# A change to a kernel

A Trainium2 kernel in raw Bass. Each change is traced through the code before it is run; then its result is given, and at the end why.

## The inputs

From the reference program:

~~~python
kernel_name = 'mk_seq_postln_d1_jaxref_r8_d602ba'
_drawn_inputs = setup_inputs
def setup_inputs(seed: int=0):
    np.random.seed(seed)
    _w = jnp.asarray
    def _L0_attn_setup():
        import jax, jax.numpy as jnp
        import numpy as np
        DIM = 128
        N_HEADS = 16
        B, T = (2, 256)
        key = jax.random.key(seed)
        ks = jax.random.split(key, 9)
        s = 1.0 / np.sqrt(DIM)
        return {'x': jax.random.normal(ks[0], (B, T, DIM), dtype=jnp.float32), 'Wq': jax.random.normal(ks[1], (DIM, DIM), dtype=jnp.float32) * s, 'bq': jnp.zeros((DIM,), dtype=jnp.float32), 'Wk': jax.random.normal(ks[2], (DIM, DIM), dtype=jnp.float32) * s, 'bk': jnp.zeros((DIM,), dtype=jnp.float32), 'Wv': jax.random.normal(ks[3], (DIM, DIM), dtype=jnp.float32) * s, 'bv': jnp.zeros((DIM,), dtype=jnp.float32), 'Wo': jax.random.normal(ks[4], (DIM, DIM), dtype=jnp.float32) * s, 'bo': jnp.zeros((DIM,), dtype=jnp.float32)}
    _L0_attn_in = _L0_attn_setup()
    def _L0_ffn_setup():
        import jax, jax.numpy as jnp
        import numpy as np
        B, S, D, E, F = (2, 128, 128, 14, 256)
        key = jax.random.key(seed)
        k0, k1, k2, k3 = jax.random.split(key, 4)
        h = jax.random.normal(k0, (B, S, D), jnp.float32)
        gate_w = jax.random.normal(k1, (E, D), jnp.float32) * 0.02
        w1 = jax.random.normal(k2, (E, D, F), jnp.float32) * (1.0 / np.sqrt(D).astype(np.float32))
        b1 = jnp.zeros((E, F), jnp.float32)
        w2 = jax.random.normal(k3, (E, F, D), jnp.float32) * (1.0 / np.sqrt(F).astype(np.float32))
        b2 = jnp.zeros((E, D), jnp.float32)
        return {'h': h, 'gate_w': gate_w, 'w1': w1, 'b1': b1, 'w2': w2, 'b2': b2}
    _L0_ffn_in = _L0_ffn_setup()
    _d = {'L0_attn_x': _L0_attn_in['x'], 'L0_attn_Wq': _L0_attn_in['Wq'], 'L0_attn_bq': _L0_attn_in['bq'], 'L0_attn_Wk': _L0_attn_in['Wk'], 'L0_attn_bk': _L0_attn_in['bk'], 'L0_attn_Wv': _L0_attn_in['Wv'], 'L0_attn_bv': _L0_attn_in['bv'], 'L0_attn_Wo': _L0_attn_in['Wo'], 'L0_attn_bo': _L0_attn_in['bo'], 'L0_ffn_gate_w': _L0_ffn_in['gate_w'], 'L0_ffn_w1': _L0_ffn_in['w1'], 'L0_ffn_b1': _L0_ffn_in['b1'], 'L0_ffn_w2': _L0_ffn_in['w2'], 'L0_ffn_b2': _L0_ffn_in['b2']}
    _x0 = _d['L0_attn_x']
    _d['L0_attn_x'] = jax.random.normal(jax.random.fold_in(jax.random.key(seed), 1), (8, 512, 128), dtype=_x0.dtype)
    del _x0
    return _d
def setup_inputs(seed=0):
    import zlib
    import numpy as np
    out = dict(_drawn_inputs(seed))
    spreads = {'L0_attn_bq': (0.0, 0.63),
     'L0_attn_bk': (0.0, 0.8),
     'L0_attn_bv': (0.0, 0.1),
     'L0_attn_bo': (0.0, 0.1),
     'L0_ffn_b1': (0.0, 0.348),
     'L0_ffn_b2': (0.0, 0.1)}
    factors = {}
    for name, (base, spread) in spreads.items():
        noise = np.random.default_rng([zlib.crc32(name.encode()), seed]).standard_normal(out[name].shape)
        drawn = base * np.exp(spread * noise) if base else spread * noise
        out[name] = jnp.asarray(drawn.astype(out[name].dtype))
    for name, factor in factors.items():
        out[name] = (out[name] * factor).astype(out[name].dtype)
    return out
~~~

## The kernel

This version passes the check below. Parts that the changes do not touch are left out, as marked.

~~~python
from contextlib import ExitStack
import concourse.bass as bass
from concourse import mybir
ALU = mybir.AluOpType
ACT = mybir.ActivationFunctionType
AX = mybir.AxisListType
F32 = mybir.dt.float32
F32R = mybir.dt.float32r
BF16 = mybir.dt.bfloat16
I32 = mybir.dt.int32
U32 = mybir.dt.uint32
def post_ln_attention_moe(nc, x, xT, WqT, bq, WkT, bk, WvT, bv, WoT, bo, gateT, w1, b1T, w2, b2, out):
    B, T, D = x.shape
    P = 128
    H = 16
    HD = D // H
    NQ = T // P
    NG = H // 4
    E, _, F = w1.shape
    FC = F // P
    NTOK = B * T
    TILES = NTOK // P
    TOPK = 2
    REG = NTOK + P
    ROW = D + 4
# ... lines 26 to 28 left out
    RING = 4
# ... lines 30 to 37 left out
    FULL = 32
# ... lines 39 to 44 left out
    NBANK = 10
    NUNIT = 5
    EB = NQ * E
    with ExitStack() as ctx:
# ... lines 49 to 63 left out
        DG = D + E
# ... lines 65 to 73 left out
        PER = NQ * TOPK * D
        side = sb("side", [P, 3 * PER])
        part = {n: side[:, T // 2 * at:T // 2 * (at + 1)].bitcast(BF16)
                for at, n in enumerate(("q_1", "q_2", "q_3", "k_1", "k_2", "k_3"))}
# ... lines 78 to 82 left out
        vst = sb("vst", [P, NQ, H, 48])
        nmax = sb("nmax", [P, NG, 16])
        nmrows = sb("nmrows", [P, 2, 32], BF16)
        probs = sb("probs", [P, 2, 2, 5 * T])
# ... lines 87 to 89 left out
        o_sb = sb("o_sb", [P, TB, 32])
# ... lines 91 to 100 left out
        x1s = [[sb(f"x1_{parity}_{choice}", [P, NQ, ROW]) for choice in ("first", "second")]
               for parity in ("even", "odd")]
        xr = sb("xr", [P, TILES * D])
# ... lines 104 to 110 left out
        rank = sb("rank", [P, NQ, E])
# ... lines 112 to 149 left out
        def fin_o(q):
            home = vst[:].rearrange("p i h w -> p (i h w)") if q < 3 else \
                side[:] if q < KNOWN else experts[:].rearrange("p e f -> p (e f)")
            at = (q % 3) * PER
# ... lines 154 to 164 left out
        psum = ctx.enter_context(nc.psum_tensor("psum", [P, 8, T], F32))
        ps_s = psum[:, 0:4, :].rearrange("p (s k) t -> p s k t", s=2)
        ps_t = psum[:, 4:6, :]
        ps_o = psum[:, 6, :]
        ps_m = psum[:, 7, :]
        S = {n: sem(n) for n in """
# ... lines 171 to 178 left out
            stats_ready aggr_ready vpe_ready rstd_ready moff_link moff_ready x1_ready x1_ids x1b_ready xr_copied
# ... lines 180 to 185 left out
        ITEMS = ("ot", "q", "k", "va", "vb", "on", "woa", "wob", "rk")
        filled = {n: sem(n + "_filled") for n in ITEMS if n not in ("ot", "on")}
        drained = {n: sem(n + "_drained") for n in ITEMS if n not in ("q", "k")}
        xs_loaded = [sem(f"xs_loaded_{r}") for r in range(STEP)]
        scattered = [sem(f"scattered_{parity}") for parity in ("even", "odd")]
        y_scattered = [sem(f"y_scattered_{r}") for r in range(STEP)]
# ... lines 192 to 234 stand in the diff
            return LINKS_POOL * min(b, KNOWN) + 2 * max(b - KNOWN, 0)
        def closing(b):
            return b == B - 1
        def last_group(b, c):
            return closing(b) and c == NG - 1
        def ahead(b, c, n):
            return b + (c + n) // NG, (c + n) % NG
        def owner(b, c, item):
# ... lines 243 to 262 stand in the diff
                body(b, b % 2)
        def multiply(eng, c):
            first = HD * (c - 1)
            eng.tensor_tensor(o_sb[:, :, first:first + 2 * HD].rearrange("p n (two d) -> p n two d", two=2),
                              ov[:].rearrange("p n (two w) -> p n two w", two=2)[:, :, :, 0:HD],
                              rz[:].unsqueeze(3).to_broadcast([P, TB, 2, HD]), ALU.mult).then_inc(S["o_ready"], 1)
        def lookup(engine, row, top, j):
            at = j if j < FULL else j - FULL
            _, found = nc.values_load_multi_w_load_instructions(
                tile_ei[j >= FULL][row:row + 1, at:at + LOOK], engines=(engine,), min_val=0, max_val=top,
# ... lines 273 to 283 left out
        def late(engine, j, n):
            first = j - lags(engine, j)[n]
# ... lines 286 to 306 left out
        def tile_live(j, count=NT):
            return 0 <= j < count
        def seg(g, j):
            h = g % 2
            at = {0: h * T, 1: 2 * T + h * T, 3: 2 * T + h * T + 3 * P, 2: 4 * T + h * 2 * P}[j]
            return at, T - P * j
        def pad_rows(eng, engine, first, end):
            eng.wait_ge(S["free_known"], 1)
            _, rows = nc.values_load_multi_w_load_instructions(
# ... lines 316 to 321 left out
        def _(sp):
# ... lines 323 to 350 left out
            def load_stacks(b, c, odd):
                if b == 0 and c == 0:
                    return
                if not (b == 0):
                    sp.wait_ge(S["st_filled"], (b - 1) * NBANK * NG + (c + 1) * NBANK)
# ... lines 356 to 363 left out
            def send_maxima(b, c):
                _, oc, n = owner(b, c, "m")
                sp.wait_ge(S["m_turned"], n + 1)
                if live(b):
                    sp.wait_ge(S["st_filled"], (b * NG + c) * NBANK + 1)
# ... lines 369 to 371 left out
            def store_part(b, name, n, odd):
# ... lines 373 to 378 left out
                first = 4 * HD if b == 0 else 0
                sp.dma_start(rows[first:P], part[f"{name}_{n}"][first:P, :].unsqueeze(1).to_broadcast(
                    [P - first, rows.shape[1], T])).then_inc(S[name + "_stored"], 16)
            def store_parts(b, name, odd):
                if name == "q" or not (b == 1):
                    for cc in range(NG):
                        taken = b if name == "q" else b - 1
                        if cc == 0:
                            taken = taken - 1
                        if not (taken == 0):
# ... lines 389 to 394 stand in the diff
                        found = lookup(mybir.EngineType.SP, 1, DUMP, j)
                    if j >= STEP:
                        sp.wait_ge(y_scattered[j % STEP], 16 * (j // STEP))
                    sp.dma_start(xs[:, j % STEP, :], xs_dram[bass.ds(found[(j - first) % LOOK], P), :]
                                 ).then_inc(xs_loaded[j % STEP], 16)
            def body(b, odd):
                for c in range(NG):
                    nb, ncg = ahead(b, c, 3)
                    if live(nb):
# ... lines 404 to 406 left out
                    if live(owner(b, c, "m")[0]):
# ... lines 408 to 423 left out
                    if c == 3 and live(b + 2):
                        store_parts(b + 2, "k", odd)
                    if c == 1 and live(b) and live(b + 1):
                        sp.wait_ge(filled["vb"], b + 1)
                        sp.dma_start(xTv_sb[:], xT[bass.ds(b + 1, 1)].rearrange("b d t -> (b d) t")
                                     ).then_inc(S["xTv_loaded"], 16)
                    if c == 2 and live(b):
                        if not (b == 0):
                            sp.wait_ge(S["xbo_ready"], b)
                        sp.dma_start(xb[:, :, 0:D], x[bass.ds(b, 1)].rearrange("b (i p) d -> p (b i) d", p=P)
                                     ).then_inc(S["x_loaded"], 16)
                    if c == 0 and b == B:
                        sp.wait_ge(S["tables_ready"], 1)
# ... lines 437 to 446 stand in the diff
            batches(body)
            load_tiles(STEP, STEP + OUT_FIRST)
# ... lines 449 to 467 left out
            sp.wait_ge(S["pv_filled"], NG * B)
# ... lines 469 to 486 left out
        def _(pool):
# ... lines 488 to 545 left out
            def positions(b, odd):
                pool.wait_ge(drained["rk"], b + 1)
                link, n = S["place_link"], placed_by(b)
                pool.tensor_tensor(placed[:], hot[:], rank[:].unsqueeze(1).to_broadcast([P, TOPK, NQ, E]), ALU.mult
                                   ).then_inc(link, 1)
                pool.wait_ge(link, n + 1)
                pool.tensor_tensor(placed[:, :, :, 0:7], placed[:, :, :, 0:7], placed[:, :, :, 7:E], ALU.add
                                   ).then_inc(link, 1)
                pool.wait_ge(link, n + 2)
                pool.tensor_tensor(placed[:, :, :, 0:3], placed[:, :, :, 0:3], placed[:, :, :, 3:6], ALU.add
                                   ).then_inc(link, 1)
                pool.wait_ge(link, n + 3)
                pool.tensor_tensor(placed[:, :, :, 0:1], placed[:, :, :, 0:1], placed[:, :, :, 1:2], ALU.add
                                   ).then_inc(link, 1)
                pool.tensor_tensor(placed[:, :, :, 2:3], placed[:, :, :, 2:3], placed[:, :, :, 6:7], ALU.add
                                   ).then_inc(link, 1)
                pool.wait_ge(link, n + 5)
                pool.tensor_tensor(posf[:].unsqueeze(3), placed[:, :, :, 0:1], placed[:, :, :, 2:3], ALU.add
                                   ).then_inc(link, 1)
                pool.wait_ge(link, n + LINKS_POOL)
                if not (b < 2):
                    pool.wait_ge(scattered[odd], (b - odd) * (NQ * TOPK * 8))
# ... lines 568 to 584 stand in the diff
                                    (4, pr[:, 2 * T:4 * T].rearrange("p (n t) -> p n t", t=T)[:, :, 3 * P:4 * P]),
                                    (5, pr[:, 4 * T:5 * T].rearrange("p (n t) -> p n t", t=2 * P)[:, :, 0:P])):
                                pool.wait_ge(S["exp_done"], n + 5 * p + upto)
                                pool.affine_select(out=view, in_=view, compare_op=ALU.is_ge, fill=0.0, base=0,
                                                   pattern=[[0, view.shape[1]], [1, P]], channel_multiplier=-1
                                                   ).then_inc(S["masked"], 1)
                            send_rows(b, c, p, odd)
                            if closing(b) and (c, p) == (2, 0):
                                place_ids(b - 1, 1 - odd)
                            if closing(b) and (c, p) in LAST["early"]:
                                send(b - 1, 1 - odd, LAST["early"][c, p])
                            if c == 0 and p == 0 and live(b - 1):
# ... lines 597 to 608 left out
            def scale_output(b, c):
                pairs = (b * NG + c) // 2
                pool.wait_ge(S["rz_ready"], pairs + 1)
                if c == 1 and b > 0:
                    pool.wait_ge(drained["on"], b)
                multiply(pool, c)
            def add_bias(b):
                pool.wait_ge(S["x_loaded"], 16 * (b + 1))
                if not (b == 0):
                    pool.wait_ge(drained["wob"], b)
                else:
                    pool.wait_ge(S["bo_folded"], 1)
                pool.wait_ge(drained["vb"], b + 1)
                pool.tensor_tensor(xbo[:], xb[:], bo_bc[:].unsqueeze(1).to_broadcast([P, NQ, DG]),
                                   ALU.add).then_inc(S["xbo_ready"], 1)
            def place_ids(b, odd):
# ... lines 625 to 628 left out
                for k in range(TOPK):
                    pool.tensor_copy(x1s[odd][k][:, :, D:D + 1].bitcast(I32), slot[:, k, :].unsqueeze(2)
                                     ).then_inc(S["x1_ids"], 1)
                pool.wait_ge(S["x1_ids"], TOPK * (b + 1))
                pool.tensor_scalar(slot[:], slot[:], float(T * TOPK), None, ALU.add).then_inc(S["slot_ready"], 1)
            def send_rows(b, c, p, odd):
# ... lines 635 to 642 stand in the diff
                    pool.wait_ge(S["x1_ids"], TOPK * (b + 1))
                    pool.wait_ge(S["x1b_ready"], b + 1)
                for n in these:
                    k, i = n // NQ, n % NQ
                    pool.indirect_dma_start(
                        xs_dram, bass.IndirectOffsetOnAxis(pos[:, odd, k, i:i + 1], 0), x1s[odd][k][:, i, :], None,
                        bounds_check=DUMP - 1).then_inc(scattered[odd], 16)
            def put_out(first, end):
                for j in range(first, end):
                    u = j % STEP
                    pool.wait_ge(S["y_copied"], j + 1)
                    pool.indirect_dma_start(
                        o_dram, bass.IndirectOffsetOnAxis(xs[:, u, D:D + 1].bitcast(I32), 0), y_sb[:, u, :], None,
# ... lines 656 to 658 left out
            def spread(n):
                these = SPREADS[n]
                at, count = these[0], len(these)
# ... lines 662 to 673 left out
        def _(act):
            def exp_bank(b, c, k):
                n = (b * NG + c) * NBANK + k
                act.wait_ge(S["st_filled"], n + 1)
                if k == 0 and not (b * NG + c < 2):
                    act.wait_ge(S["pv_first"], b * NG + c - 1)
                if k == 2 and not (b * NG + c < 2):
                    act.wait_ge(S["pv_filled"], b * NG + c - 1)
                p, kk = k // 5, k % 5
                act.activation(probs[:, c % 2, p, kk * T:(kk + 1) * T], ps_t[:, k % 2, :], ACT.Exp,
                               scale=SCALE).then_inc(S["exp_done"], 1)
# ... lines 685 to 695 left out
            def keep_values(b, item):
                first = 0 if item == "va" else 2
                halves = ps_m[:, 0:2 * DG].rearrange("p (i w) -> p i w", i=2)
                act.wait_ge(filled[item], b + 1)
# ... lines 700 to 703 left out
                if item == "va" and not (b == 0):
                    act.wait_ge(S["xbo_ready"], b)
                act.activation(xb[:, first:first + 2, D:DG], halves[:, :, D:DG], ACT.Copy
                               ).then_inc(drained[item], 1)
            def layernorm_rows(b, rows, odd):
                if not (b < 2):
                    act.wait_ge(scattered[odd], (b - odd) * (NQ * TOPK * 8))
                    act.wait_ge(S["xr_copied"], 16 * (b - 1))
                act.wait_ge(S["moff_ready"], b + 1)
                for i in rows:
                    act.activation(x1s[odd][0][:, i, 0:D], y[:, i, 0:D], ACT.Identity, bias=moff[:, i:i + 1],
                                   scale=rstd_of(b)[:, i:i + 1]).then_inc(S["x1_ready"], 1)
# ... lines 716 to 736 stand in the diff
                        if b == B and (c, k) == (0, 0):
                            act.wait_ge(S["iota_ready"], 7)
                            act.activation(hT_sb[:, 1, 0:1], tile_no[:], ACT.Gelu)
                        if b == B:
                            for j in TAIL["act"].get((c, k), ()):
# ... lines 742 to 757 left out
            def step(j):
# ... lines 759 to 764 left out
                if tile_live(j):
# ... lines 766 to 768 left out
                    for ch in range(FC):
                        last = act.activation(hT_sb[:, j % RING, P * ch:P * ch + P], psum[:, 2 + j % 2, P * ch:P * ch + P],
                                              ACT.Gelu, bias=expert(j)[:, B1_AT + ch:B1_AT + ch + 1])
                    last.then_inc(S["gelu_done"], 1)
# ... lines 773 to 787 left out
            def scale_rows(q, rows):
                for n in rows:
                    at = xr[:, q * T + P * n:q * T + P * n + P]
# ... lines 791 to 801 left out
        def _(pe):
            def columns(out, stationary, moving, **flags):
                for g in range(4):
                    last = pe.matmul(out[32 * g:32 * g + 32], stationary[:, 32 * g:32 * g + 32], moving,
                                     skip_group_check=True, **flags)
# ... lines 807 to 811 left out
            def score_unit(b, c, u):
# ... lines 813 to 823 left out
                for x in range(2):
                    bank = ps_s[:, (c + u) % 2, x, :]
                    for t, at in UNIT_PARTS[u]:
                        first, w = TWO * t + STRIP * x, TWO * t + STRIP * (x + 1)
# ... lines 828 to 831 left out
                    masked = TWO - STRIP * x
                    t, at = UNIT_PARTS[u][-1]
                    end = at + TWO * (t + 1)
# ... lines 835 to 840 left out
                    for g in range(4):
                        last = pe.matmul(diag_blocks[32 * g:32 * g + 32], bident[:, 0:STRIP],
                                         bmask[:, 0:len(UNIT_PARTS[u]), 0:masked], start=False, stop=True,
                                         skip_group_check=True)
                    last.then_inc(S["s_filled"], 1)
            def score_bank(b, c, k):
                n = (b * NG + c) * NBANK + k
                if k == 0:
                    pe.wait_ge(S["m_rows"], 32 * (b * NG + c + 1))
                if not (n < 2):
                    pe.wait_ge(S["exp_done"], n - 1)
                pair, kk = k // 5, k % 5
                for g in (2 * pair, 2 * pair + 1):
                    for j in range(NQ):
                        at, w = seg(g, j)
                        if at // T == kk:
                            last = columns(ps_t[:, k % 2, at % T:at % T + w],
                                           kst[:, c, g % 2, pair, P * j:P * j + P],
                                           qst[:, c, pair, P * j:T], start=True, stop=True)
                            if last_group(b, c):
# ... lines 861 to 886 stand in the diff
                    pe.wait_ge(S["wq_loaded" if name == "q" else "wk_loaded"], 16)
                pe.wait_ge(S["xT_loaded"], 16 * (b + 1))
                whole_or_columns(b, bank, (wq_sb if name == "q" else wk_sb)[:], xT_sb[:], True
                                 ).then_inc(filled[name], 1)
            def take_off(b, name, n, bank):
# ... lines 892 to 894 left out
                whole_or_columns(b, bank, nident[:], part[f"{name}_{n}"][:], False
                                 ).then_inc(S[name + "_left"], 1)
            def shared(b, c, k, item, odd):
                ob, oc, n = owner(b, c, item)
# ... lines 899 to 904 stand in the diff
                    pe.wait_ge(drained[prev[0]], prev[1])
                if item in ("q", "k"):
                    if item == "k" and b == 0:
                        pe.wait_ge(S["bo_folded"], 1)
                    project(ob, item, ps_m)
                    return
                halves = ps_m[:, 0:2 * DG].rearrange("p (i w) -> p i w", i=2)
                if item in ("va", "vb"):
                    if ob == 0 and item == "va":
                        pe.wait_ge(S["weights_loaded"], 16)
                    pe.wait_ge(S["xTv_loaded"], 16 * (ob + 1))
                    for n in range(2):
                        i = n if item == "va" else n + 2
                        last = columns(halves[:, n, :], xTv_sb[:, P * i:P * i + P], wv_sb[:], start=True, stop=True)
                if item in ("woa", "wob"):
                    if closing(ob) and item == "woa":
                        pe.wait_ge(S["tables_ready"], 1)
                    pe.wait_ge(drained["on"], ob + 1)
                    for n in range(2):
                        i = n if item == "woa" else n + 2
                        last = columns(halves[:, n, :], onT_sb[:, P * i:P * i + P], wo_sb[:], start=True, stop=True)
                if item == "rk":
                    if ob == 0:
                        pe.wait_ge(S["const_ready"], 4)
                    pe.wait_ge(S["hot_ready"], ob + 1)
                    columns(ps_m[:, 0:EB], tri[:], hotb[:].rearrange("p i e -> p (i e)"), start=True, stop=False)
                    for i in range(NQ):
                        behind = NQ - i
                        last = columns(ps_m[:, E * (i + 1):EB + E].rearrange("p (n e) -> p n e", e=E), ones[:],
                                       hotb[:, i:i + 1, :].to_broadcast([P, behind, E]), start=False,
                                       stop=(i == NQ - 1))
                last.then_inc(filled[item], 1)
            def body(b, odd):
                for c in range(NG):
                    sb_, sc_ = ahead(b, c, 2)
                    pb_, pc_ = ahead(b, c, -1)
                    if b == -1 and c == 2:
                        pe.wait_ge(S["st_zeroed"], 2)
                        pe.wait_ge(S["idents_ready"], 2)
# ... lines 944 to 950 stand in the diff
                        if live(b):
                            score_bank(b, c, k)
                        pv_at = PV_LAST if b == B else PV_AT
                        if k in pv_at and live(pb_):
                            pv(pb_, pc_, pv_at[k])
                        if (b, c) == (0, 2) and k in FOLD_AT:
                            fold(FOLD_AT[k])
                        if b == B:
                            for j in TAIL["pe"].get((c, k), ()):
# ... lines 960 to 970 stand in the diff
            def turn_table(n):
                if n == 0:
                    pe.wait_ge(drained["rk"], B - 1)
                    pe.wait_ge(S["first_link"], FIRST_STEPS)
                else:
                    pe.wait_ge(drained["rk"], B)
# ... lines 977 to 982 left out
            def fold(part):
                if part == 0:
                    pe.wait_ge(drained["vb"], 1)
# ... lines 986 to 988 left out
                if part == 1:
                    pe.wait_ge(S["w_turned_out"], 1)
                    pe.wait_ge(S["gate_centred"], 1)
                    for n in range(2):
                        last = pe.matmul(ps_m[:, E * n:E * n + E], turned_w[:, n, :], wv_sb[:, D:DG],
                                         start=True, stop=True)
                    last.then_inc(S["gate_folded"], 1)
# ... lines 996 to 1000 left out
            def step(j):
                first, second = late("pe", j, 0), late("pe", j, 1)
                if tile_live(j):
# ... lines 1004 to 1007 left out
                    else:
                        pe.wait_ge(S["s_reduced"], NUNIT * NG * B)
                        pe.wait_ge(S["experts_loaded"], 16 * 5)
                    pe.transpose(psum[:, j % 2, 0:P], xs[:, r, 0:D], ident[:]).then_inc(S["xsT_filled"], 1)
                if tile_live(first):
                    pe.wait_ge(S["xsT_copied"], first + 1)
                    pe.wait_ge(S["w_copied"], first + 1)
                    if first >= 2:
                        pe.wait_ge(S["gelu_done"], first - 1)
                    for ch in range(FC):
                        last = pe.matmul(psum[:, 2 + first % 2, P * ch:P * ch + P], expert(first)[:, P * ch:P * ch + P],
                                         xsT[:, first % RING, :], start=True, stop=True)
                    last.then_inc(S["h_filled"], 1)
                if tile_live(second):
# ... lines 1022 to 1032 left out
                    for ch in range(FC):
                        last = pe.matmul(y_bank(second), hT_sb[:, second % RING, P * ch:P * ch + P],
# ... lines 1035 to 1037 left out
            def warm_up():
                pe.wait_ge(S["scratch_src"], 4)
                for _ in range(5):
                    pe.matmul(ps_o, filler[:, 0, 0:P], filler[:, 0, 0:T], start=True, stop=True,
                              skip_group_check=True)
# ... lines 1043 to 1062 left out
            for n in (1, 2, 3):
                last = pick("q", n, 1, ps_t[:, 0, :])
# ... lines 1065 to 1095 left out
        def _(dve):
# ... lines 1097 to 1152 left out
            def reduce_unit(b, c, u):
# ... lines 1154 to 1156 left out
                for t, at in UNIT_PARTS[u]:
                    last = dve.tensor_reduce(nmax[:, c, 2 * t:2 * t + 2], ps[:, :, at:at + TWO * (t + 1)], AX.X,
                                             ALU.max, negate=True)
                last.then_inc(S["s_reduced"], 1)
            def normalise(b, c, by_dve):
                pairs = (b * NG + c) // 2
                dve.wait_ge(S["pv_filled"], b * NG + c + 1)
                if not (pairs < 1):
                    dve.wait_ge(S["o_ready"], pairs)
                dve.transpose(ov[:].rearrange("p n w -> p (n w)"), ps_o).then_inc(drained["ot"], 1)
                dve.wait_ge(drained["ot"], pairs + 1)
                halves = ov[:].rearrange("p n (two w) -> p n two w", two=2)
                dve.reciprocal(rz[:].unsqueeze(3), halves[:, :, :, HD:HD + 1]).then_inc(S["rz_ready"], 1)
                if by_dve:
                    dve.wait_ge(S["rz_ready"], pairs + 1)
                    multiply(dve, c)
            def turn_rows(b):
                if not (b == 0):
                    dve.wait_ge(filled["wob"], b)
                dve.wait_ge(S["o_ready"], NG // 2 * (b + 1))
                dve.transpose(onT_sb[:], o_sb[:].rearrange("p n w -> p (n w)")).then_inc(drained["on"], 1)
# ... lines 1178 to 1201 left out
            def last_bias():
                dve.wait_ge(S["x_loaded"], 16 * B)
                dve.wait_ge(drained["wob"], B - 1)
                dve.wait_ge(drained["vb"], B)
                dve.tensor_tensor(xbo[:], xb[:], bo_bc[:].unsqueeze(1).to_broadcast([P, NQ, DG]),
                                  ALU.add).then_inc(S["xbo_ready"], 1)
            def statistics(b, rows):
                dve.wait_ge(drained["woa" if rows[0] == 0 else "wob"], b + 1)
                for i in rows:
                    dve.bn_stats(st[:, i, :], y[:, i, 0:D]).then_inc(S["stats_ready"], 1)
# ... lines 1212 to 1214 left out
                    dve.bn_aggr(mv[:, i, :], st[:, i, :]).then_inc(S["aggr_ready"], 1)
            def shared(b, c, item, odd):
# ... lines 1217 to 1222 stand in the diff
                    halves = ps_m[:, 0:2 * DG].rearrange("p (i w) -> p i w", i=2)
                    dve.wait_ge(filled[item], ob + 1)
                    if item == "woa":
                        dve.wait_ge(S["xbo_ready"], ob + 1)
                        if not (ob == 0):
                            dve.wait_ge(S["lg_link"], ob)
                    dve.tensor_tensor(y[:, first:first + 2, :], halves, xbo[:, first:first + 2, :], ALU.add
                                      ).then_inc(done, 1)
                if item == "rk":
                    dve.wait_ge(filled["rk"], ob + 1)
                    dve.wait_ge(S["top_link"], NTOP * (ob + 1))
                    dve.tensor_tensor(rank[:], ps_m[:, 0:EB].rearrange("p (i e) -> p i e", i=NQ),
                                      nxt[:].unsqueeze(1).to_broadcast([P, NQ, E]), ALU.add
                                      ).then_inc(S["rank_link"], 1)
                    dve.wait_ge(S["rank_link"], ob + 1)
                    dve.tensor_tensor(nxt[:], nxt[:], ps_m[:, EB:EB + E], ALU.add).then_inc(done, 1)
            def logits(b):
                dve.wait_ge(drained["wob"], b + 1)
# ... lines 1241 to 1246 left out
            def top_part(b, part):
                link = S["top_link"]
                if part == 0:
                    dve.wait_ge(drained["woa"], b + 1)
                    dve.wait_ge(drained["wob"], b + 1)
                    for i in range(NQ):
                        dve.max(best[:, b * NQ + i, :], y[:, i, D:DG]).then_inc(link, 1)
                if part == 1:
                    for i in range(NQ):
                        top_wait(b, i + 1)
                        dve.max_index(best_at[:, i, :], best[:, b * NQ + i, :], y[:, i, D:DG]).then_inc(link, 1)
                if part == 2:
                    top_wait(b, 2 * NQ)
                    if not (b == 0):
                        dve.wait_ge(S["place_link"], placed_by(b - 1) + 1)
                    dve.tensor_tensor(hot[:], column[:].unsqueeze(1).to_broadcast([P, TOPK, NQ, E]),
                                      best_at[:, :, 0:TOPK].rearrange("p i k -> p k i").unsqueeze(3).to_broadcast(
                                          [P, TOPK, NQ, E]), ALU.is_equal).then_inc(link, 1)
                if part == 3:
                    top_wait(b, NTOP)
                    dve.tensor_tensor(hotb[:], hot[:, 0], hot[:, 1], ALU.add).then_inc(S["hot_ready"], 1)
                if part == 4 and b == B - 1:
                    dve.wait_ge(S["lg_link"], B)
                    dve.tensor_tensor(top_v[:], best[:, :, 0:TOPK], rstd[:].unsqueeze(2).to_broadcast([P, TILES, TOPK]),
                                      ALU.mult).then_inc(link, 1)
                    top_wait(b, NTOP + 1)
                    every = lgm[:].rearrange("p (t e) -> p t e", e=E)
                    dve.tensor_tensor(every, every, top_v[:, :, 0:1].to_broadcast([P, TILES, E]),
                                      ALU.subtract).then_inc(link, 1)
                    dve.tensor_tensor(dm[:], top_v[:, :, 1], top_v[:, :, 0], ALU.subtract).then_inc(link, 1)
            def counts():
                return dve.tensor_tensor(tabs[:, 0, :], nxt[:], reg0[:], ALU.subtract)
            def tiles(table, last_part):
# ... lines 1280 to 1347 left out
            def step(j):
# ... lines 1349 to 1352 left out
                if tile_live(y_of) and (j < TAIL_STEPS["dve"] or y_of >= TAIL_STEPS["dve"] - ADD_LAG):
                    if y_of == 0:
                        dve.wait_ge(S["pv_filled"], NG * B - 1)
# ... lines 1356 to 1358 left out
                if tile_live(j):
# ... lines 1360 to 1363 left out
                    if j == WR // 2:
                        dve.wait_ge(S["st_filled"], NBANK * NG * B)
# ... lines 1366 to 1380 left out
            def rank_part(b, part, odd):
                link, n = S["place_link"], placed_by(b)
                if part == 0:
                    dve.wait_ge(S["pos_ready"], b)
                    dve.wait_ge(drained["rk"], b + 1)
# ... lines 1386 to 1395 left out
            def body(b, odd):
                for c in range(NG):
# ... lines 1398 to 1400 left out
                    sb_, sc_ = ahead(b, c, 2)
                    for k in range(NBANK):
                        if k in UNIT_AT and live(sb_):
                            reduce_unit(sb_, sc_, UNIT_AT[k])
                            if UNIT_AT[k] == NUNIT - 1:
                                split_maxima(sb_, sc_)
                        parity, ot_at, back = OT_LAST if b == B else OT_AT
                        if k == ot_at and live(ahead(b, c, back)[0]) and c % 2 == parity:
# ... lines 1409 to 1425 stand in the diff
                        if (c, k) == IDS_AT and b == B:
# ... lines 1427 to 1435 stand in the diff
                            for j in TAIL["dve"].get((c, k), ()):
# ... lines 1437 to 1443 stand in the diff
                            first_table(1)
                        if closing(b) and (c, k) == TABLE_AT[3]:
# ... lines 1446 to 1457 left out
            dve.wait_ge(S["xr_copied"], 16 * B)
            for q in range(B + 1):
# ... lines 1460 to 1464 left out
                if g >= 0:
# ... lines 1466 to 1468 left out
                    for n in range(NQ):
                        dve.bn_stats(fin_st[:, g % 2, n, :], xr[:, g * T + P * n:g * T + P * n + P]).then_inc(S["fin_moments"], 1)
# ... lines 1471 to 1519 left out
~~~

## The check

Each version is built for the chip and then run in the instruction-level simulator with its race detector on. The run must end, and the outputs must be finite and agree with the reference within bounds. A version can fail by a data race, a semaphore race, a deadlock, NaN or inf, wrong values, a read of memory that it has not written, or a refusal by the build. The simulator fills memory that was never written with NaN and refuses most reads of bytes that still belong to an earlier tile.

## Change 1, to the kernel above

~~~diff
--- before.py
+++ after.py
@@ -192,43 +192,52 @@
         o_loaded = [sem(f"o_loaded_{q}") for q in range(B)]
         out_stored = sem("out_stored")
         qk_loaded = [sem(f"qk_loaded_{c}") for c in range(NG)]
-        MISC = {
-            (0, 2): "q", (0, 9): "va",
-            (1, 1): "vb", (1, 3): "woa", (1, 5): "wob",
-            (2, 4): "rk", (3, 2): "k"}
-        PART_STEP = 2
+        PART_STEP = 3
         UNIT_AT = {1: 0, 3: 1, 5: 2, 7: 3, 9: 4}
         STRIP = 32
         TWO = 2 * STRIP
         UNIT_PARTS = ([(7, 0)], [(6, 0), (0, 7 * TWO)], [(5, 0), (1, 6 * TWO)], [(4, 0), (2, 5 * TWO)], [(3, 0)])
-        PV_AT = {4: (0,), 8: (1, 3, 2)}
-        PV_LAST = {6: (0,), 9: (1, 3, 2)}
+        PIECES = {"0a": (0, 0, T // 2), "0b": (0, T // 2, T), "1": (1, P, T), "3": (3, 3 * P, T), "2": (2, 2 * P, T)}
+        PV_AT = {3: ("0a",), 5: ("0b",), 7: ("1",), 9: ("3", "2")}
+        PV_LAST = {6: ("0a", "0b"), 9: ("1", "3", "2")}
         PV_MASKS = {0: 4, 1: 4, 3: 5, 2: 6}
         PV_EXPS = {0: 7, 1: 9, 3: 9, 2: 10}
-        OT_AT = (0, 8, -1)
-        ON_AT = (1, 1)
+        OT_AT = (1, 0, -2)
         OT_LAST = (1, 0, -2)
         FOLD_AT = {0: 0, 3: 1, 6: 2}
-        SHARED_AT = {(1, 4): "woa", (1, 6): "wob", (2, 5): "rk"}
-        STATS_AT = {(1, 5): (0, 1), (1, 7): (2, 3)}
-        AGGR_AT = (1, 8)
+        STEADY = {
+            "misc": {(0, 1): "q", (0, 9): "va", (1, 1): "vb", (1, 3): "rk_late", (1, 6): "woa", (1, 8): "wob", (2, 1): "k"},
+            "on": (1, 4),
+            "shared": {(1, 3): "rk_late", (1, 6): "woa", (1, 8): "wob"},
+            "stats": {(1, 7): (0, 1), (1, 9): (2, 3)}, "aggr": (2, 0),
+            "top": {(2, 6): (0,), (3, 4): (1,)}, "top_late": {(0, 2): (2,), (0, 6): (3,)},
+            "ln": {(3, 0): (0,), (3, 2): (1,), (3, 4): (2,), (3, 6): (3,)}, "copy": (3, 8), "rank": None}
+        OPENING = dict(STEADY, misc={(0, 1): "q", (0, 9): "va", (1, 1): "vb", (3, 1): "k"})
+        CLOSING = {
+            "misc": {(0, 9): "va", (1, 1): "vb", (1, 3): "rk_late", (1, 6): "woa", (1, 8): "wob", (2, 9): "rk"},
+            "on": (1, 3),
+            "shared": {(1, 4): "rk_late", (1, 7): "woa", (1, 9): "wob", (3, 0): "rk"},
+            "stats": {(1, 8): (0, 1), (2, 0): (2, 3)}, "aggr": (2, 1),
+            "top": {(2, 1): (0,), (2, 3): (1,), (2, 4): (2,), (2, 5): (3,)}, "top_late": {(0, 2): (2,), (0, 6): (3,)},
+            "ln": {(2, 6): (0, 1), (2, 8): (2, 3)}, "copy": (3, 0), "rank": (3, 0)}
+        ENDING = {
+            "misc": {(1, 3): "woa", (1, 5): "wob", (2, 4): "rk"},
+            "on": None,
+            "shared": {(1, 4): "woa", (1, 6): "wob", (2, 5): "rk"},
+            "stats": {(1, 5): (0, 1), (1, 7): (2, 3)}, "aggr": (1, 8),
+            "top": {(1, 8): (0,), (2, 0): (1,), (2, 1): (2,), (2, 2): (3,), (3, 4): (4,)}, "top_late": {},
+            "ln": {(2, 6): (0, 1), (2, 8): (2, 3)}, "copy": (3, 1), "rank": (2, 6)}
         LOGITS_AT = (2, 2)
-        RANK_AT = (2, 6)
-        LN_AT = {(2, 6): (0, 1), (2, 8): (2, 3)}
-        TOP_AT = {(1, 8): (0,), (2, 0): (1,), (2, 1): (2,), (2, 2): (3,), (3, 4): (4,)}
         NTOP = 2 * NQ + 1
         LINKS_POOL = 6
         LAST = {
-            "ln": {(2, 4): (0, 1), (2, 6): (2, 3)},
-            "copy": (2, 8),
-            "scatter": {(0, 0): (2,), (0, 1): (3, 4), (1, 0): (5, 6), (1, 1): (7,)},
+            "scatter": {(1, 1): (0, 1), (2, 0): (2, 3, 4, 5), (2, 1): (6, 7)},
             "early": {(2, 1): range(TOPK * NQ)}}
         TABLE_AT = ((2, 0), (3, 0), (3, 7), (3, 8))
         BIAS_AT = (0, 3)
         IDS_AT = (0, 4)
         OFFSET_AT = (2, 1)
-        SCATTER_NEXT = {(3, 1): (0, 1)}
-        SCATTER_AT = {(0, 0): (2,), (0, 1): (3,), (1, 0): (4,), (1, 1): (5,), (2, 0): (6,), (2, 1): (7,)}
+        SCATTER_AT = {(1, 1): (0,), (2, 0): (1, 2), (2, 1): (3,), (3, 0): (4, 5), (3, 1): (6, 7)}
         def live(b):
             return 0 <= b < B
         def placed_by(b):
@@ -243,20 +252,17 @@
             if item == "m":
                 bb, cc = ahead(b, c, 1)
                 return bb, cc, bb * NG + cc
-            bb = b + {"q": 1, "k": 2, "va": 0, "vb": 0}.get(item, -1)
+            bb = b + {"q": 1, "k": 2, "va": 0, "vb": 0, "rk_late": -2}.get(item, -1)
             return bb, None, bb
-        ORDER = sorted(MISC)
+        def plan(b):
+            return OPENING if b < 1 else ENDING if b == B else CLOSING if closing(b) else STEADY
+        PRODUCTS = [(bb, at, plan(bb)["misc"][at]) for bb in range(-1, B + 1) for at in sorted(plan(bb)["misc"])]
         def before(b, c, k):
-            n = ORDER.index((c, k))
-            bb = b
-            for _ in range(3 * len(ORDER)):
-                n -= 1
-                if n < 0:
-                    n, bb = len(ORDER) - 1, bb - 1
-                item = MISC[ORDER[n]]
-                ob, _, count = owner(bb, ORDER[n][0], item)
+            n = PRODUCTS.index((b, (c, k), plan(b)["misc"][c, k]))
+            for bb, at, item in reversed(PRODUCTS[:n]):
+                ob, _, count = owner(bb, at[0], item)
                 if live(ob):
-                    return item, count + 1
+                    return item.removesuffix("_late"), count + 1
             return None
         def batches(body):
             for b in range(-1, B + 1):
@@ -389,6 +395,10 @@
                             sp.wait_ge(qk_loaded[cc], taken * 48)
                 for n in (1, 2, 3):
                     store_part(b, name, n, odd)
+            def keep_rows(b, odd):
+                sp.wait_ge(S["x1_ready"], (b + 1) * NQ)
+                sp.dma_start(xr[:, bass.ds(b * T, T)].rearrange("p (i d) -> p i d", i=NQ), x1s[odd][0][:, :, 0:D]
+                             ).then_inc(S["xr_copied"], 16)
             def load_tiles(first, end):
                 for j in range(first, end):
                     if (j - first) % LOOK == 0:
@@ -437,10 +447,10 @@
                         for parity in range(2):
                             sp.wait_ge(scattered[parity], KNOWN // 2 * NQ * TOPK * 16)
                         load_tiles(0, STEP)
-                    if c == 2 and live(b - 1):
-                        sp.wait_ge(S["x1_ready"], b * NQ)
-                        sp.dma_start(xr[:, bass.ds((b - 1) * T, T)].rearrange("p (i d) -> p i d", i=NQ),
-                                     x1s[1 - odd][0][:, :, 0:D]).then_inc(S["xr_copied"], 16)
+                    if c == 0 and live(b - 2):
+                        keep_rows(b - 2, odd)
+                    if c == 2 and b == B:
+                        keep_rows(b - 1, 1 - odd)
             for n in (1, 2, 3):
                 store_part(0, "k", n, 0)
                 store_part(0, "q", n, 0)
@@ -568,17 +578,17 @@
                 pool.tensor_copy(pos[:, odd, :, :], posf[:]).then_inc(S["pos_ready"], 1)
             def body(b, odd):
                 for c in range(NG):
-                    if c == 3 and live(b) and live(b - 1) and not closing(b):
-                        positions(b - 1, 1 - odd)
                     if live(b):
                         n = (b * NG + c) * NBANK
                         for p in range(2):
-                            if p == 1 and c == 0 and live(b - 1):
+                            if p == 0 and c == 1 and live(b - 1):
                                 scale_output(b - 1, 3)
-                            if p == 1 and c == 2 and not closing(b):
+                            if p == 0 and c == 3 and not closing(b):
                                 scale_output(b, 1)
-                            if c == 1 and p == 1 and live(b - 1):
+                            if c == 2 and p == (0 if closing(b) else 1) and live(b - 1):
                                 reciprocal_spread(b - 1)
+                            if c == 1 and p == 1 and live(b - 2) and b < B:
+                                positions(b - 2, odd)
                             pr = probs[:, c % 2, p, :]
                             for upto, view in () if last_group(b, c) else (
                                     (4, pr[:, 0:4 * T].rearrange("p (n t) -> p n t", t=T)[:, :, 0:P]),
@@ -635,8 +645,6 @@
                 at = LAST["scatter"] if closing(b) else SCATTER_AT
                 if (c, p) in at and live(b - 2):
                     send(b - 2, odd, at[c, p])
-                if (c, p) in SCATTER_NEXT and live(b - 1) and not closing(b):
-                    send(b - 1, 1 - odd, SCATTER_NEXT[c, p])
             def send(b, odd, these):
                 if 0 in these:
                     pool.wait_ge(S["pos_ready"], b + 1)
@@ -716,21 +724,22 @@
             def body(b, odd):
                 for c in range(NG):
                     for k in range(NBANK):
-                        item = MISC.get((c, k - 1) if k else (c - 1, NBANK - 1))
+                        misc = plan(b)["misc"]
+                        item = misc.get((c, k - 1) if k else (c - 1, NBANK - 1))
                         if item in ("va", "vb") and live(owner(b, c, item)[0]):
                             keep_values(owner(b, c, item)[0], item)
                         for name in ("q", "k"):
                             for n in (1, 2, 3):
-                                if MISC.get((c, k - 1 - PART_STEP * (n - 1))) == name:
+                                if misc.get((c, k - 1 - PART_STEP * (n - 1))) == name:
                                     ob = owner(b, c, name)[0]
                                     if live(ob) and not (ob == 0):
                                         take_part(ob, name, n, ps_m)
                         if live(b):
                             exp_bank(b, c, k)
-                        ln_at = LAST["ln"] if closing(b) else LN_AT
+                        ln_at = plan(b)["ln"]
                         if (c, k) in ln_at and live(b - 1):
                             layernorm_rows(b - 1, ln_at[c, k], 1 - odd)
-                        if (c, k) == (LAST["copy"] if closing(b) else (3, 1)) and live(b - 1):
+                        if (c, k) == plan(b)["copy"] and live(b - 1):
                             act.wait_ge(S["x1_ready"], NQ * b)
                             act.activation(x1s[1 - odd][1][:, :, 0:D], x1s[1 - odd][0][:, :, 0:D], ACT.Copy
                                            ).then_inc(S["x1b_ready"], 1)
@@ -861,26 +870,28 @@
                                 last = columns(ps_t[:, k % 2, at % T:at % T + P], bmask[:, 0, :], bident[:],
                                                start=False, stop=True)
                 last.then_inc(S["st_filled"], 1)
-            def pv(b, c, tiles):
+            def pv(b, c, pieces):
                 n = b * NG + c
                 if last_group(b, c):
-                    pe.wait_ge(S["exp_done"], NBANK * n + max(PV_EXPS[j] for j in tiles))
+                    pe.wait_ge(S["exp_done"], NBANK * n + max(PV_EXPS[PIECES[piece][0]] for piece in pieces))
                 else:
-                    pe.wait_ge(S["masked"], 6 * n + max(PV_MASKS[j] for j in tiles))
-                if 0 in tiles:
+                    pe.wait_ge(S["masked"], 6 * n + max(PV_MASKS[PIECES[piece][0]] for piece in pieces))
+                if "0a" in pieces:
                     pe.wait_ge(drained["vb"], b + 1)
                     if c % 2 == 0 and n >= 2:
                         pe.wait_ge(drained["ot"], n // 2)
-                for j in tiles:
+                for piece in pieces:
+                    j, first, end = PIECES[piece]
                     for g in range(4):
-                        at, w = seg(g, j)
+                        at = seg(g, j)[0] - P * j
                         own = 16 - 16 * (c % 2)
-                        last = pe.matmul(ps_o[32 * g:32 * g + 32, P * j:T], vst[:, j, 4 * c + g, own:own + 32],
-                                         probs[:, c % 2, g // 2, at:at + w], start=(j == 0 and c % 2 == 0),
-                                         stop=(j == 2 and c % 2 == 1), skip_group_check=True)
-                    if j == 0:
+                        last = pe.matmul(ps_o[32 * g:32 * g + 32, first:end], vst[:, j, 4 * c + g, own:own + 32],
+                                         probs[:, c % 2, g // 2, at + first:at + end],
+                                         start=(piece == "0a" and c % 2 == 0), stop=(piece == "2" and c % 2 == 1),
+                                         skip_group_check=True)
+                    if piece == "0b":
                         last.then_inc(S["pv_first"], 1)
-                if 2 in tiles:
+                if "2" in pieces:
                     last.then_inc(S["pv_filled"], 1)
             def project(b, name, bank):
                 if b == 0:
@@ -899,6 +910,7 @@
                 if not live(ob) or (item in ("q", "k") and ob == 0):
                     return
                 prev = before(b, c, k)
+                item = item.removesuffix("_late")
                 if prev is not None and prev[0] in ("q", "k"):
                     pe.wait_ge(S[prev[0] + "_parts"], 3 * prev[1])
                 elif prev is not None:
@@ -944,7 +956,7 @@
                         pe.wait_ge(S["masks_ready"], 8)
                     waiting = (b, c) == (-1, 3)
                     if waiting:
-                        shared(b, c, 2, "k", odd)
+                        shared(b, c, 1, "k", odd)
                     for k in range(NBANK):
                         if k in UNIT_AT and live(sb_):
                             score_unit(sb_, sc_, UNIT_AT[k])
@@ -960,11 +972,12 @@
                                 step(j)
                         if closing(b) and (c, k) == TABLE_AT[2]:
                             turn_table(0)
-                        if (c, k) in MISC and not (waiting and MISC[c, k] == "k"):
-                            shared(b, c, k, MISC[c, k], odd)
+                        misc = plan(b)["misc"]
+                        if (c, k) in misc and not (waiting and misc[c, k] == "k"):
+                            shared(b, c, k, misc[c, k], odd)
                         for name in ("q", "k"):
                             for n in (1, 2):
-                                if MISC.get((c, k - PART_STEP * n)) == name:
+                                if misc.get((c, k - PART_STEP * n)) == name:
                                     ob = owner(b, c, name)[0]
                                     if live(ob) and not (ob == 0):
                                         take_off(ob, name, n, ps_m)
@@ -1217,6 +1230,7 @@
                 ob, oc, n = owner(b, c, item)
                 if not live(ob):
                     return
+                item = item.removesuffix("_late")
                 done = drained[item]
                 if item in ("woa", "wob"):
                     first = 0 if item == "woa" else 2
@@ -1409,17 +1423,17 @@
                             normalise(*ahead(b, c, back), b == B or closing(b) and c > 0)
                             if b == B:
                                 turn_rows(b - 1)
-                        if (c, k) == ON_AT and live(b) and live(b - 1):
+                        if (c, k) == plan(b)["on"] and live(b - 1):
                             turn_rows(b - 1)
                         if (b, c) == (0, 2) and k - 1 in FOLD_AT:
                             fold(FOLD_AT[k - 1])
-                        if (c, k) in SHARED_AT:
-                            shared(b, c, SHARED_AT[c, k], odd)
-                        if (c, k) in STATS_AT and live(b - 1):
-                            statistics(b - 1, STATS_AT[c, k])
-                        if (c, k) == AGGR_AT and live(b - 1):
+                        if (c, k) in plan(b)["shared"]:
+                            shared(b, c, plan(b)["shared"][c, k], odd)
+                        if (c, k) in plan(b)["stats"] and live(b - 1):
+                            statistics(b - 1, plan(b)["stats"][c, k])
+                        if (c, k) == plan(b)["aggr"] and live(b - 1):
                             aggregates(b - 1)
-                        if (c, k) == AGGR_AT and b == B:
+                        if (c, k) == plan(b)["aggr"] and b == B:
                             last_variance()
                         if (c, k) == OFFSET_AT and b == B:
                             last_offset()
@@ -1427,9 +1441,12 @@
                             last_ids()
                         if (c, k) == LOGITS_AT and b == B:
                             logits(b - 1)
-                        if (c, k) in TOP_AT and live(b - 1):
-                            for part in TOP_AT[c, k]:
+                        if (c, k) in plan(b)["top"] and live(b - 1):
+                            for part in plan(b)["top"][c, k]:
                                 top_part(b - 1, part)
+                        if (c, k) in plan(b)["top_late"] and live(b - 2):
+                            for part in plan(b)["top_late"][c, k]:
+                                top_part(b - 2, part)
                         if b == B and (c, k) == BIAS_AT:
                             last_bias()
                         if b == B:
@@ -1437,7 +1454,7 @@
                                 step(j)
                         if closing(b) and (c, k) == TABLE_AT[0]:
                             first_table(0)
-                        if (c, k) == RANK_AT and live(b - 1) and b >= B - 1:
+                        if (c, k) == plan(b)["rank"] and live(b - 1):
                             for n in range(3):
                                 rank_part(b - 1, n, 1 - odd)
                         if closing(b) and (c, k) == TABLE_AT[1]:
~~~

### Trace

1. Hunks, in order.
 - Tables: `MISC`, `SHARED_AT`, `TOP_AT` and the like become `STEADY`, `OPENING`, `CLOSING`, `ENDING`. `PART_STEP` goes 2 to 3. `PIECES` splits value tile 0. `OT_AT` goes (0,8,-1) to (1,0,-2). The scatter tables move.
 - `owner`, `plan`, `before`: `rk_late` belongs to batch b-2; the ps_m order comes from `PRODUCTS`.
 - SP: `keep_rows`, x1s to xr, semaphore `xr_copied`.
 - Pool: `positions(b - 2)`, moved `scale_output` and `reciprocal_spread`, no `SCATTER_NEXT`.
 - ACT: plan lookups for ps_m drains, layernorm, copy.
 - PE: `pv` by pieces on ps_o; suffix removal; `shared(b, c, 1, "k", odd)`.
 - DVE: plan lookups, `top_late`; the `normalise` call stands as context.

2. Sizes: B=8, T=512, NQ=4, NG=4, H=16, HD=8. Bodies run -1 to 8. `plan` gives OPENING for -1 and 0, STEADY for 1 to 6, CLOSING for 7, ENDING for 8. Ranks: `rk_late` in bodies 2 to 7 covers batches 0 to 5; CLOSING `rk` covers 6; ENDING covers 7. Each batch is ranked once.

3. Does `before` find each entry? The early call in body -1 passes (3,1), and OPENING has `(3, 1): "k"`. `item.removesuffix("_late")` returns "rk", a key of `drained`. In body 2, `woa` follows `rk_late` of batch 0, so PE waits `drained["rk"]` >= 1, raised by DVE at (1,3). That closes.

4. `PART_STEP` 3: q at (0,1) gives PE `take_off` at k=4 and 7, and ACT `take_part` at k=2, 5, 8. va at 9 then waits `q_parts`. k at (2,1) follows the same pattern inside c=2. No part crosses a group boundary.

5. `pv` pieces. "0a" covers columns 0:256 with `start=True` on even c; "0b" covers 256:512 with start false. The Trainium skill's PSUM page says the first-matmul flag clears written-bits over the whole 2 KiB bank in the written quadrants, and a later matmul overwrites where the bit is clear. Each g writes its own 32-partition quadrant, so "0b" overwrites stale data. Piece 3: at = seg base - 384, first = 384, so the source begins at the segment base. `pv_first` rises on "0b", after "0a" in PE order. Correct.

6. Top-two chain in body b: part 2 of b-2 at (0,2), part 3 at (0,6), then part 0 of b-1 at (2,6) and part 1 at (3,4). `top_link` therefore counts 9 per batch in batch order. Part 2 waits `placed_by(b - 1) + 1`, raised by the previous `positions` in Pool's body one earlier. That `positions` waits `drained["rk"]`, so PE has already read the old `hotb` and Pool the old `rank`. CLOSING part 2 of batch 6 at (2,4) waits for positions(5), which Pool runs at (1,1) once `rk_late` of 5 drains at (1,4). No cycle.

7. y: ACT reads it in layernorm at (3,0) to (3,6); DVE overwrites it next body at (1,6). Is the read ordered first? PE's `rk_late` waits ACT's `drained["vb"]`, issued after layernorm on ACT, a strict FIFO engine; `woa` follows on PE and DVE waits `filled[item]`. The chain exists. For batch 7, DVE's `pv_filled` wait rests on later exponentials of ACT.

8. x1s: batch b-1 in body b waits `scattered[odd]` at (b-1-odd)*64 in its own parity. Scatters of b-3 were issued in body b-1, and `xr_copied` 16*(b-2) covers `keep_rows` through b-3. No reuse too early. CLOSING `send(6)` at Pool (2,1) waits `pos_ready` 7 from DVE (3,0); the masks of c=2 were issued before it, and the last group uses none, so it does not block PE.

9. Output pairs. DVE runs `if k == ot_at and live(...) and c % 2 == parity`, now at c=1 and c=3, k=0. At c=1 the group is (b-1,3); at c=3 it is (b,1). The argument is `b == B or closing(b) and c > 0`.
 Pool has `if p == 0 and c == 1 and live(b - 1): scale_output(b - 1, 3)` and `if p == 0 and c == 3 and not closing(b): scale_output(b, 1)`.
 - Body 1, c=1: by_dve false, Pool scales (0,3). One multiply.
 - Body 4, c=3: by_dve false, Pool scales (4,1). One.
 - Body 7, c=3: by_dve true, Pool excluded. One.
 - Body 7, c=1: closing(7) and 1 > 0 is true, so DVE multiplies (6,3). Pool's c=1 line has no closing guard, so Pool multiplies (6,3) too.
 Does old code have this split? Its c values were 0 and 2, so `c > 0` picked only (7,1), which Pool skipped. The test did not move with the table.

10. Numbers for that case. Group 27, pairs = 13. DVE raises `rz_ready` to 14. DVE waits 14 and runs `multiply(dve, 3)`; Pool waits 14 in `scale_output` and runs `multiply(pool, 3)`. In both, first = 16 and the output is `o_sb[:, :, 16:32]`, over the same 128 partitions.
 Does anything order them? Pool's extra wait, `drained["on"]`, applies only for c == 1, not 3. DVE takes no wait on Pool before its multiply: `o_ready` >= 13 was for the previous pair. Two engines write the same SBUF bytes unordered.

11. The count: `o_ready` is 13 before, then DVE and Pool each add one, to 15. `turn_rows(6)` at (1,3) waits `o_ready` >= 14, which either increment satisfies. Its transpose may read `o_sb` while Pool still writes. Later waits on 14 and above are off by one as well; and since either of the two unordered increments can meet the wait for 14, a semaphore race comes with it. Values would be equal in both writes, so wrong numbers are not the first symptom.

12. Weighing: the ring, plans, pieces and late ranks close on the lines printed. The certain fault is the duplicated multiply in body 7, c=1. The conflicting writes are met before the ambiguous `o_ready` wait that follows them, so a data race on `o_sb` is forecast first, with a semaphore race as the alternative name for the same fault.

Verdict before the run: it fails with a data race (chance of passing: 4 in 100).

### Result

The version failed with a data race.

~~~text
RaceCondition: Single-core race (core 0)
WRITE(o_sb) without proper synchronization with prior op WRITE(o_sb) which is DVE instruction #505, but this WRITE is only synchronized with DVE instructions through #504.
Prior Instruction I-13866 : DVE TensorTensor wait:S[rz_ready]>=14 out=[dt.float32@o_sb_set+16:[[512, 128], [32, 16], [1, 16]]] in=[dt.float32@ov_set:[[512, 128], [16, 32], [1, 8]], dt.float32@rz_set:[[32, 128], [1, 32], [0, 8]]] op=AluOpType.mult  update:S[o_ready]++1
Current Instruction I-2182 :  PL TensorTensor wait:S[rz_ready]>=14 out=[dt.float32@o_sb_set+16:[[512, 128], [32, 16], [1, 16]]] in=[dt.float32@ov_set:[[512, 128], [16, 32], [1, 8]], dt.float32@rz_set:[[32, 128], [1, 32], [0, 8]]] op=AluOpType.mult  update:S[o_ready]++1
~~~

## Trying a fix

Step 10 found this fault. DVE #505 (I-13866) and Pool's I-2182 both run `multiply` for group (6, 3) after `rz_ready` >= 14, on `o_sb` from offset 16. `c > 0` must become `c > 1`, so that DVE scales only the pair that Pool's `not closing(b)` leaves out.

~~~diff
--- before.py
+++ after.py
@@ -1421,5 +1421,5 @@
                         parity, ot_at, back = OT_LAST if b == B else OT_AT
                         if k == ot_at and live(ahead(b, c, back)[0]) and c % 2 == parity:
-                            normalise(*ahead(b, c, back), b == B or closing(b) and c > 0)
+                            normalise(*ahead(b, c, back), b == B or closing(b) and c > 1)
                             if b == B:
                                 turn_rows(b - 1)
~~~

In body 7 Pool alone scales (6, 3) at c = 1 and DVE alone scales (7, 1) at c = 3, so `o_ready` rises once per pair and `turn_rows(6)` waits for Pool's write at 14. Pool reaches that multiply before the masks of c = 1, as in earlier bodies, so no cycle is expected. The risk is a second fault in the late ranks, row buffers or left-out lines of the closing body, which the race hid. Chance of passing: 77 in 100.

The patched version passed the check.

The run confirms that the single write of (6, 3) by Pool clears the race and that nothing else fails the check; the patched version was not run on a chip. It cures the fault, and gives up only DVE's multiply of that pair. Adding `and not closing(b)` to Pool's c == 1 line should also serve, by the printed lines, but was not run. The cause's "DVE scales only the pair" holds for body 7: `b == B` also gives DVE (7, 3).

## Why change 1 failed

The rule, from the message: two engines' writes to the same bytes need an order. In the passing kernel `OT_AT = (0, 8, -1)` visited c=0 and c=2, so `c > 0` chose only (7, 1) in the closing body, the pair that Pool skips. That agreement with the table protected these lines.

A chip is exposed too, not run. Both writes carry the same product, but `o_ready` then stands at 15, and at 16 after (7, 1). In the last body `turn_rows(7)` waits for 16, already met before the multiply of (7, 3) completes on DVE. The Trainium skill's VectorE page says a same-engine read after write with no semaphore wait can read stale data.

The trace in hindsight. Steps 9 and 10 decided it, and both hold. Step 11's count recounts: 13 becomes 15, while `turn_rows(6)` waits for 14. In the patched version the count is 14 after (6, 3), 15 after (7, 1) and 16 after (7, 3), so each wait again names its own pair. The pass fits the closings of steps 3 to 8, for the simulator only. Step 7's remark on batch 7 was not traced in full.

To carry over. When a schedule table that decides which loop index handles a job is moved, re-evaluate every test on that index which splits the job between engines, in the closing iteration too: each job needs one writer, or writers with an order between them, and exactly the increments that its waits count.
